# A change to a kernel

A Trainium2 kernel in raw Bass. Each change is traced through the code before it is run; then its result is given, and at the end why.

## The inputs

From the reference program:

~~~python
kernel_name = 'mk_gnn_ffn_d1_gnn_r8_28f693'
~~~

The reference program's inputs, by name, type and shape:

~~~text
x: float32 [6250, 256]
src: int32 [100000]
dst: int32 [100000]
edge_type_500: int32 [100000]
L0_gnn_relation_emb: float32 [500, 256]
L0_gnn_msg_w: float32 [4, 64, 64]
L0_gnn_msg_b: float32 [4, 64]
L0_gnn_upd_w: float32 [4, 64, 64]
L0_gnn_upd_b: float32 [4, 64]
L0_gnn_gate_w: float32 [1, 256]
L0_gnn_gate_b: float32 [1]
L0_ffn_Wr: float32 [256, 8]
L0_ffn_br: float32 [8]
L0_ffn_W1: float32 [8, 256, 256]
L0_ffn_b1: float32 [8, 256]
L0_ffn_g1: float32 [8, 256]
L0_ffn_be1: float32 [8, 256]
L0_ffn_m1: float32 [8, 256]
L0_ffn_v1: float32 [8, 256]
L0_ffn_W2: float32 [8, 256, 256]
L0_ffn_b2: float32 [8, 256]
L0_ffn_g2: float32 [8, 256]
L0_ffn_be2: float32 [8, 256]
L0_ffn_m2: float32 [8, 256]
L0_ffn_v2: float32 [8, 256]
L0_ffn_Wo: float32 [8, 256, 256]
L0_ffn_bo: float32 [8, 256]
~~~

## The kernel

This version passes the check below. Parts that the changes do not touch are left out, as marked.

~~~python
from contextlib import ExitStack
import numpy as np
import concourse.bass as bass
from concourse import mybir
P = 128
D = 256
DX = 260
NE = 8
W = 64
SB = 4
GT = 2
GS = 8
LEAD = 4
LN_EPS = 1e-5
BN_EPS = 1e-3
NEG = ((0, 3), (1, 2), (2, 3))
def sizes(n, e):
    nt = -(-n // P)
    ng = -(-nt // GT)
    nsb = GS * (ng - 2) + GS + LEAD
    assert nt == GT * (ng - 1) + 1 and 0 <= nsb * SB * P - e, (nt, ng, nsb, e)
    return nt, ng, nsb
def build(nc, a, out, n, e, nrel):
    fp32, f32r, i32, bf16 = mybir.dt.float32, mybir.dt.float32r, mybir.dt.int32, mybir.dt.bfloat16
    ALU, ACT, AX = mybir.AluOpType, mybir.ActivationFunctionType, mybir.AxisListType
    NT, NG, NSB = sizes(n, e)
    NB = NSB * SB
    NBI = NB + GS * SB
    NP = NT * P
    RT = nrel // 4
    T = GT * P
    AW = 3 * T
    NW = T // W
    HB = max(h for h in range(1, 17) if NB % (2 * h) == 0)
    ds = bass.ds
    htab = nc.dram_tensor("h_table", [NP, DX], fp32, kind="Internal").ap()
    rtab = nc.dram_tensor("r_table", [nrel + 1, DX], fp32, kind="Internal").ap()
    ctx = ExitStack()
    with ctx:
        def sb(name, shape, dt=fp32):
            return ctx.enter_context(nc.sbuf_tensor(name, shape, dt))
        def sem(name):
            return ctx.enter_context(nc.semaphore(name))
        agg = sb("agg", [P, 3, AW])
# ... lines 45 to 47 left out
        def sb0(name, shape, dt=fp32):
            return early.enter_context(nc.sbuf_tensor(name, shape, dt))
        w1, w2, wo = (sb(x, [P, NE, 2, D]) for x in ("w1", "w2", "wo"))
        H = sb("H", [P, 4, SB * DX])
        R = sb("R", [P, 2, SB * DX])
# ... lines 53 to 57 left out
        S = sb("S", [P, 2, SB, W], f32r)
        Psb = sb("Psb", [W, 2, DX])
# ... lines 60 to 67 left out
        UT = sb("UT", [P, 2, D])
# ... lines 69 to 78 left out
        ident = sb("ident", [P, P])
# ... lines 80 to 124 left out
        ssq = small[:, P + NT:]
        dsr = acc[:, 1, 0:NT]
        hsc = acc[:, 1, 64:64 + NT]
        hbi = acc[:, 1, 128:128 + NT]
        def bank(name):
            return ctx.enter_context(nc.psum_tensor(name, [P, 512], fp32))
        Z = [bank("z0"), bank("z1"), bank("z2")]
        Y = [bank("y0"), bank("y1")]
        PA = bank("pa")
        PT = [bank("pt0"), bank("pt1")]
        ld_idx, ld_dst, ld_rel, ld_cl, ld_bn, ld_ffn = (sem(x) for x in
            ("ld_idx", "ld_dst", "ld_rel", "ld_clifford", "ld_bn", "ld_experts"))
        ld_x = sem("ld_x")
        ld_typ = sem("ld_typ")
        consts, iotas = sem("consts"), sem("iotas")
        bins, oh_lo_done, oh_hi_done, oh_used, deg_done = (sem(x) for x in
            ("bins", "oh_lo_done", "oh_hi_done", "oh_used", "deg_done"))
        stats, ln_var, ln_sd, hscaled, tab_h, tab_r, r_ready, z_ready = (sem(x) for x in
            ("stats", "ln_var", "ln_sd", "hscaled", "tab_h", "tab_r", "r_ready", "z_ready"))
        gsum, gexp, cl_ready, w2_mm, base_mm, base_row, bn_in, bn_sd, ds_in, ds_sd = (sem(x) for x in
            ("gate_sum", "gate_exp", "clifford_ready", "w2_mm", "base_mm", "base_row",
             "bn_in", "bn_sd", "ds_in", "ds_sd"))
        z_dve, flag_in, flag_all, flag_done, tabs = (sem(x) for x in
            ("startup_dve", "flag_in", "flag_all", "flag_done", "tables"))
        act_own, pool_own, z_row = sem("startup_act"), sem("startup_pool"), sem("zero_row")
        HIT = NB // (2 * HB)
        assert HIT * 2 * HB == NB
        XC = 7
        NC = NT // XC if NT % XC == 0 else 1
        XN = NT // NC
        with nc.Block() as block:
            @block.sync
            def _(sp):
                sp.dma_start(src[:, :], a["src"]).then_inc(ld_idx, 16)
                sp.dma_start(dst_i, a["dst"]).then_inc(ld_dst, 16)
                sp.dma_start(rel[0:RT, :, :], a["rel"].rearrange("(k p) d -> p k d", k=4)).then_inc(ld_rel, 16)
                sp.dma_start(gwb[0:RT, :], a["gw"].partition_broadcast(RT)).then_inc(ld_rel, 16)
                sp.dma_start(gbc[0:RT, :], a["gb"].partition_broadcast(RT)).then_inc(ld_rel, 16)
                xv = a["x"].rearrange("(t p) d -> p t d", p=P)
                for c in range(NC):
                    sp.dma_start(xall[:, c * XN:(c + 1) * XN, 0:D], xv[:, c * XN:(c + 1) * XN, :]).then_inc(ld_x, 16)
                sp.dma_start(typ[:, :], a["typ"]).then_inc(ld_typ, 16)
                sp.dma_start(km[:, :, 0:D], a["km"].rearrange("(k p) d -> p k d", p=P)).then_inc(ld_cl, 16)
                sp.dma_start(UT[:, :, :], a["ut"].rearrange("(k p) d -> p k d", p=P)).then_inc(ld_cl, 16)
                sp.dma_start(mb, a["mb"]).then_inc(ld_cl, 16)
                sp.dma_start(ub_all[:, :], a["ub"].partition_broadcast(P)).then_inc(ld_cl, 16)
                sp.dma_start(bn[:, :, :, :], a["bn"]).then_inc(ld_bn, 16)
                sp.dma_start(wr[:, :, :], a["wr"].rearrange("(k p) d -> p k d", p=P)).then_inc(ld_ffn, 16)
                sp.dma_start(br_all[:, :], a["br"].partition_broadcast(P)).then_inc(ld_ffn, 16)
                sp.dma_start(bo, a["bo"]).then_inc(ld_ffn, 16)
                for t, name in ((w1, "w1"), (w2, "w2"), (wo, "wo")):
                    for i in range(NE):
                        sp.dma_start(t[:, i, :, :], a[name][i, :, :].rearrange("(k p) d -> p k d", p=P)).then_inc(ld_ffn, 16)
                sp.wait_ge(r_ready, 1)
                sp.dma_start(rtab[0:nrel, :].rearrange("(k p) c -> p k c", k=4), rext[0:RT, :, :]).then_inc(tab_r, 16)
                sp.wait_ge(z_row, 1)
                sp.dma_start(rtab[nrel:nrel + 1, :], zrow).then_inc(tab_r, 16)
                hv = htab.rearrange("(t p) c -> p t c", p=P)
                for c in range(NC):
                    sp.wait_ge(hscaled, c + 1)
                    sp.dma_start(hv[:, c * XN:(c + 1) * XN, :], xall[:, c * XN:(c + 1) * XN, :]).then_inc(tab_h, 16)
                sp.wait_ge(tab_r, 32)
                sp.wait_ge(tab_h, 16 * NC)
                sp.wait_ge(ld_ffn, 16 * (3 + 3 * NE))
                sp.wait_ge(ld_idx, 16)
                sp.wait_ge(ld_typ, 16)
            @block.gpsimd
            def _(pool):
                pool.iota(iota_f, pattern=[[1, P]], base=0, channel_multiplier=0,
                          allow_small_or_imprecise_dtypes=True).then_inc(iotas, 1)
                pool.iota(iota_cb, pattern=[[1, P], [0, HB]], base=0, channel_multiplier=0,
                          allow_small_or_imprecise_dtypes=True).then_inc(iotas, 1)
                pool.memset(ident[:, :], 0.0).then_inc(pool_own, 1)
                pool.wait_ge(pool_own, 1)
                pool.affine_select(out=ident[:, :], in_=ident[:, :], compare_op=ALU.not_equal, fill=1.0,
                                   base=0, pattern=[[-1, P]], channel_multiplier=1).then_inc(consts, 1)
                pool.memset(xall[:, :, D:DX], 0.0).then_inc(pool_own, 1)
                pool.wait_ge(pool_own, 2)
                pool.memset(xall[:, :, D + 1:D + 2], 1.0).then_inc(consts, 1)
                pool.wait_ge(flag_in, 1)
                pool.partition_all_reduce(flag[:, 1:2], flag[:, 0:1], P, bass.bass_isa.ReduceOp.max).then_inc(flag_all, 1)
            @block.scalar
            def _(act):
                own = [0]
                def link(ins):
                    own[0] += 1
                    ins.then_inc(act_own, 1)
                    act.wait_ge(act_own, own[0])
                act.wait_ge(gsum, 1)
                nc.scalar.activation(egate[0:RT, :], gate[0:RT, :], ACT.Exp, scale=-1.0).then_inc(gexp, 1)
                for c in range(NC):
                    act.wait_ge(ld_x, 16 * NC)
                    for t in range(c * XN, (c + 1) * XN):
                        last = nc.scalar.activation(sq, xall[:, t, 0:D], ACT.Copy, accum_out=ssum[:, t:t + 1])
                        link(last)
                act.mul(mean[:, 0:NT], ssum, -1.0 / D).then_inc(stats, 1)
                act.wait_ge(stats, 1)
                for t in range(NT):
                    link(nc.scalar.activation(sq, xall[:, t, 0:D], ACT.Square, bias=mean[:, t:t + 1],
                                              accum_out=ssq[:, t:t + 1]))
                act.sem_inc(stats, 1)
                act.wait_ge(ln_var, 1)
                nc.scalar.activation(rstd[:, 0:NT], rstd[:, 0:NT], ACT.Sqrt).then_inc(ln_sd, 1)
                act.wait_ge(ds_in, 1)
                nc.scalar.activation(dsr, dsr, ACT.Sqrt).then_inc(ds_sd, 1)
                act.wait_ge(bn_in, 1)
                nc.scalar.activation(bns[:, :, 0, :], bns[:, :, 0, :], ACT.Sqrt).then_inc(bn_sd, 1)
            @block.tensor
            def _(pe):
                pe.wait_ge(oh_lo_done, 1)
                with pe.Fori(0, HIT) as i:
                    for h in range(2):
                        pe.wait_ge(oh_lo_done, i * 2 + h + 2)
                        for b in range(HB):
                            last = pe.matmul(Y[0][:, 0:NT], oh_lo[h][:, :, b], oh_hi[h][:, :, b],
                                             start=False, stop=True, skip_group_check=True)
                        last.then_inc(oh_used, 1)
                pe.wait_ge(base_row, 1)
                pe.matmul(Z[0][:, 0:NSB], ones0, dloc[0:1, 0:NB:SB],
                          start=True, stop=True).then_inc(base_mm, 1)
                pe.wait_ge(cl_ready, 1)
                for m in range(2):
                    for k in range(2):
                        pe.matmul(Z[1][:, m * D:(m + 1) * D], km[:, k, m * P:(m + 1) * P], UT[:, k, :],
                                  start=k == 0, stop=k == 1)
                for k in range(2):
                    last = pe.matmul(Y[1][0:1, 0:D], mb[:, k:k + 1], UT[:, k, :], start=k == 0, stop=k == 1)
                last.then_inc(w2_mm, 1)
            @block.vector
            def _(dve):
                own = [0]
                def link(ins):
                    own[0] += 1
                    ins.then_inc(z_dve, 1)
                    dve.wait_ge(z_dve, own[0])
                v = nc.vector
                dve.wait_ge(ld_rel, 48)
                for k in range(4):
                    link(v.tensor_tensor(rprod[0:RT, :], rel[0:RT, k, :], gwb[0:RT, :], ALU.mult))
                    link(v.reduce_sum(gate[0:RT, k:k + 1], rprod[0:RT, :], AX.X))
                v.tensor_scalar(gate[0:RT, :], gate[0:RT, :], gbc[0:RT, :], None, ALU.add).then_inc(gsum, 1)
                dve.wait_ge(ld_idx, 16)
                dve.wait_ge(iotas, 2)
# ... lines 268 to 290 left out
                dve.wait_ge(ld_bn, 16)
                v.tensor_scalar(bns[:, :, 0, :], bn[:, :, 4, :], BN_EPS, None, ALU.add).then_inc(bn_in, 1)
                dve.wait_ge(ds_sd, 1)
                link(v.reciprocal(dsr, dsr))
# ... lines 295 to 334 left out
                for g in range(NG - 2):
                    lo = (GS * (g + 1) + LEAD - 2) * SB
                    hi = (GS * (g + 2) + LEAD - 2) * SB if g < NG - 3 else NB
                    link(v.memset(tmp[:, lo:hi], float(T * (g + 1))))
                link(v.tensor_tensor(viol, tmp, dloc[:, 0:NB], ALU.subtract))
                link(v.tensor_scalar(col, viol[0:1, 0:NB:SB], -1.0, 0.0, ALU.mult, ALU.max))
                v.tensor_scalar(base_i, col, float(AW - W), None, ALU.min)
                link(v.tensor_scalar(tmp, viol, -1.0, float(W - AW), ALU.mult, ALU.add))
                link(v.tensor_tensor(viol, viol, tmp, ALU.max))
                dve.wait_ge(base_mm, 1)
# ... lines 345 to 348 left out
                link(v.tensor_tensor(viol, viol, tmp, ALU.max))
                link(v.tensor_scalar(tmp, dloc[:, 0:NB], float(1 - W), None, ALU.add))
                link(v.tensor_tensor(viol, viol, tmp, ALU.max))
                v.reduce_max(flag[:, 0:1], viol, AX.X).then_inc(flag_in, 1)
# ... lines 353 to 357 left out
                v.tensor_copy(umb[0:1, :], Y[1][0:1, 0:D])
                v.tensor_copy(sel[:, :], ident[0:2, 1:2])
                dve.wait_ge(tab_h, 16 * NC)
                v.memset(agg[:, :, :], 0.0)
                v.tensor_copy(idx[:, 0, 0, :], src[:, (GS + LEAD + 0 * GS // 2) * SB:(GS + LEAD + 1 * GS // 2) * SB])
                v.tensor_copy(idx[:, 1, 0, :], src[:, (GS + LEAD + 1 * GS // 2) * SB:(GS + LEAD + 2 * GS // 2) * SB])
                dve.wait_ge(ld_typ, 16)
                v.tensor_copy(idx[:, 0, 1, :], typ[:, (GS + LEAD + 0 * GS // 2) * SB:(GS + LEAD + 1 * GS // 2) * SB])
                link(v.tensor_copy(idx[:, 1, 1, :], typ[:, (GS + LEAD + 1 * GS // 2) * SB:(GS + LEAD + 2 * GS // 2) * SB]))
        early.close()
        Xh = sb("Xh", [P, 2, SB * DX], f32r)
        Xl = sb("Xl", [P, 2, SB * DX], f32r)
        hi_done, lo_done = sem("products_hi"), sem("products_lo")
        gath = [sem(f"gathered{i}") for i in range(4)]
        prod, s_ready, mm_done, p_evac, tr_done, added, idx_ok, idx_put = (sem(x) for x in
            ("products", "onehots", "window_sums", "sums_copied", "sums_turned", "sums_added", "idx_used", "idx_put"))
        x_loaded, xg_free, z_full, z_free, y_full, y_free, hg_ready, at_ready = (sem(x) for x in
            ("x_loaded", "xg_free", "z_full", "z_free", "y_full", "y_free", "hg_ready", "at_ready"))
        dd_in, dd_sd, var_in, var_sd, sm_in, sm_exp, wg_ready, wT_ready, out_ready, out_stored = (sem(x) for x in
            ("dd_in", "dd_sd", "var_in", "var_sd", "sm_in", "sm_exp", "wg_ready", "wT_ready", "out_ready", "out_stored"))
        issued, turning, measured = sem("superblocks_issued"), sem("superblocks_turning"), sem("tiles_measured")
        f_own = [sem(f"vector_own{i}") for i in range(4)]
        g_idx, g_gath, g_s, g_mm, g_ev, g_tr, g_add, g_own = (sem(x) for x in
            ("g_idx", "g_gath", "g_s", "g_mm", "g_ev", "g_tr", "g_add", "g_own"))
        ZF = 4 + 4 * NE
        YF = 1 + GT + 1 + GT // 2 * (NE + 2)
        POS = ["A", "B1", "s0", "s2", "s3", "s5", "s6", "s8"]
        assert len(POS) == GS
        HG = GS // 2
        def jn(J, d):
            return J + d
        def wait(eng, s, J, v):
            if isinstance(v, int) and v <= 0:
                return
            eng.wait_ge(s, v)
        def fill_no(J, j, d=0):
            if isinstance(J, int):
                return 128 * ((J + d) // 4 + 1)
            return (J - j) * 32 + 128 * ((j + d) // 4 + 1)
        def sb_pool(pool, J, j, cols):
            wait(pool, lo_done, J, J - 3)
            wait(pool, prod, J, J - 1)
            pool.sem_inc(issued, 1)
            for b in range(SB):
                for tab, dst_, ix in ((rtab, R[:, j % 2, b * DX:(b + 1) * DX], cols(1, b)),
                                      (htab, H[:, j % 4, b * DX:(b + 1) * DX], cols(0, b))):
                    pool.indirect_dma_start(out=dst_, out_offset=None, in_=tab,
                                            in_offset=bass.IndirectOffsetOnAxis(ap=ix, axis=0)).then_inc(gath[j % 4], 16)
        def sb_product(dve, J, j):
            dve.wait_ge(gath[j % 4], fill_no(J, j))
            nc.vector.tensor_tensor(H[:, j % 4, :], H[:, j % 4, :], R[:, j % 2, :], ALU.mult).then_inc(prod, 1)
            wait(dve, mm_done, J, J - 1)
            nc.vector.tensor_tensor(
                S[:, j % 2, :, :], dloc[:, ds(J * SB, SB)].unsqueeze(2).to_broadcast([P, SB, W]),
                iota_w[:, :].unsqueeze(1).to_broadcast([P, SB, W]), ALU.is_equal).then_inc(s_ready, 1)
        def split_hi(act, J, j):
            act.wait_ge(prod, J + 1)
            wait(act, mm_done, J, J - 1)
            nc.scalar.activation(Xh[:, j % 2, :], H[:, j % 4, :], ACT.Copy).then_inc(hi_done, 1)
        def split_lo(dve, J, j):
            dve.wait_ge(hi_done, J + 1)
            nc.vector.tensor_tensor(Xl[:, j % 2, :], H[:, j % 4, :], Xh[:, j % 2, :].bitcast(fp32), ALU.subtract).then_inc(lo_done, 1)
        def sb_add(dve, J, j):
            if isinstance(J, int) and J < 0:
                return
            at = dve.value_load(base_i[0:1, ds(J, 1)], min_val=0, max_val=AW - W)
            wait(dve, added, J, J)
            dve.wait_ge(tr_done, J + 1)
            w_ = aggT[:, :, ds(at, W)]
            nc.vector.tensor_tensor(w_, w_, PT[j % 2][:, 0:2 * W].rearrange("p (k w) -> p k w", k=2), ALU.add)
            c_ = aggC[:, ds(at, W)]
            nc.vector.tensor_tensor(c_, c_, PT[j % 2][0:2, 2 * W:3 * W], ALU.add).then_inc(added, 1)
        def sb_dve(dve, J, j):
            sb_product(dve, J + 1, j + 1)
            sb_add(dve, J - 2, j - 2)
            split_lo(dve, J + 1, j + 1)
        def sb_turn(pe, J, j):
            if isinstance(J, int) and J < 0:
                return
            pe.wait_ge(p_evac, J + 1)
            wait(pe, added, J, J - 1)
            pe.sem_inc(turning, 1)
            for k, (lo, hi) in enumerate(((0, P), (P, D), (D, D + 2))):
                last = pe.transpose(PT[j % 2][0:hi - lo, k * W:(k + 1) * W], Psb[:, j % 2, lo:hi], ident[0:W, 0:W])
            last.then_inc(tr_done, 1)
        def sb_pe(pe, J, j):
            pe.wait_ge(s_ready, J + 1)
            wait(pe, p_evac, J, J)
            pe.wait_ge(lo_done, J + 1)
            for b in range(SB):
                for x in (Xh, Xl):
                    last = pe.matmul(PA[0:W, 0:D + 2], S[:, j % 2, b, :], x[:, j % 2, b * DX:b * DX + D + 2],
                                     start=b == 0 and x is Xh, stop=b == SB - 1 and x is Xl)
            last.then_inc(mm_done, 1)
            sb_turn(pe, J - 1, j - 1)
        def sb_act(act, J, j):
            split_hi(act, J + 1, j + 1)
            act.wait_ge(mm_done, J + 1)
            wait(act, tr_done, J, J - 1)
            nc.scalar.activation(Psb[:, j % 2, 0:D + 2], PA[0:W, 0:D + 2], ACT.Copy).then_inc(p_evac, 1)
        def none(pos):
            pass
        def grp_sp(sp, g, nt, nxt):
            if nxt:
                sp.wait_ge(xg_free, g + 1)
                load_x(sp, g + 1, nxt)
            sp.wait_ge(out_ready, g + 1)
            if isinstance(g, int) and nt < GT:
                rows = n - g * T
                sp.dma_start(out[g * T:n, :], acc[0:rows, 0, :]).then_inc(out_stored, 16)
            else:
                sp.dma_start(out[ds(g * T, T), :].rearrange("(t p) d -> p t d", p=P), acc[:, :, :]).then_inc(out_stored, 16)
        def load_x(sp, g, nt):
            sp.dma_start(xg[:, 0:nt, :], a["x"][ds(g * T, nt * P), :].rearrange("(t p) d -> p t d", p=P)).then_inc(x_loaded, 16)
        class Fill:
            def __init__(self, g, per, banks, first=0):
                assert per % banks == 0
                self.base, self.n, self.banks = g * per, first, banks
            def take(self):
                self.n += 1
                return (self.n - 1) % self.banks, self.base + self.n
        def turn(pe, z, nt, ready):
            pe.wait_ge(hg_ready, ready)
            for k in range(2):
                i, no = z.take()
                pe.wait_ge(z_free, no)
                for t in range(nt):
                    last = pe.transpose(Z[i][:, t * P:(t + 1) * P], hg[:, t, k * P:(k + 1) * P], ident[:, :])
                last.then_inc(z_full, 1)
            return no
        def grp_pe(pe, g, nt, hook, nxt):
            z, y = Fill(g, ZF, 3, 2), Fill(g, YF, 2)
            N = nt * P
            hook("A")
            pe.wait_ge(at_ready, g + 1)
            i, no = y.take()
            pe.wait_ge(y_free, no)
            for t in range(nt):
                last = pe.matmul(Y[i][:, t:t + 1], aC[:, t * P:(t + 1) * P], sel[:, :], start=True, stop=True)
            last.then_inc(y_full, 1)
            hook("B0")
            pe.wait_ge(z_free, z.base + 2 + 3)
            for t in range(nt):
                i, no = y.take()
                pe.wait_ge(y_free, no)
                c = slice(t * P, (t + 1) * P)
                pe.matmul(Y[i][:, 0:D], hT[:, 0, c], UT[:, 0, :], start=True, stop=False)
                pe.matmul(Y[i][:, 0:D], hT[:, 1, c], UT[:, 1, :], start=False, stop=True)
                pe.matmul(Y[i][:, D:2 * D], aT[:, 0, c], W2T[:, 0, :], start=True, stop=False)
                pe.matmul(Y[i][:, D:2 * D], aT[:, 1, c], W2T[:, 1, :], start=False, stop=False)
                pe.matmul(Y[i][:, D:2 * D], aC[:, c], umb[:, :], start=False, stop=True).then_inc(y_full, 1)
            hook("B1")
            zno = turn(pe, z, nt, g * 2 + 2)
            pe.wait_ge(z_free, zno + 3)
            i, no = y.take()
            pe.wait_ge(y_free, no)
            for t in range(nt):
                c = slice(t * P, (t + 1) * P)
                o = Y[i][:, t * NE:(t + 1) * NE]
                pe.matmul(o, hT[:, 0, c], wr[:, 0, :], start=True, stop=False)
                last = pe.matmul(o, hT[:, 1, c], wr[:, 1, :], start=False, stop=True)
            last.then_inc(y_full, 1)
            done1, done2 = {}, {}
            def layer(wt, x, e_, done, need):
                for m in range(2):
                    i, no = z.take()
                    pe.wait_ge(z_free, no)
                    if need is not None and m == 0:
                        pe.wait_ge(z_free, need + 3)
                    for k in range(2):
                        last = pe.matmul(Z[i][:, 0:N], wt[:, e_, k, m * P:(m + 1) * P], x[:, k, 0:N], start=k == 0, stop=k == 1)
                    last.then_inc(z_full, 1)
                    done[e_] = no
            for s in range(NE + 2):
                if s == 2:
                    pe.wait_ge(wg_ready, g + 1)
                    for hf in range((nt + 1) // 2):
                        i, no = y.take()
                        pe.wait_ge(y_free, no)
                        for t in range(2 * hf, min(nt, 2 * hf + 2)):
                            last = pe.transpose(Y[i][0:NE, (t % 2) * P:(t % 2 + 1) * P], wg[:, t, :], ident[:, :])
                        last.then_inc(y_full, 1)
                if s < NE:
                    layer(w1, hT, s, done1, None)
                if 0 < s <= NE:
                    layer(w2, h1[:, (s - 1) % 2, :, :], s - 1, done2, done1[s - 1])
                if s == NE and nxt:
                    turn(pe, z, nxt, g * 2 + 3)
                if s > 1:
                    e_ = s - 2
                    pe.wait_ge(z_free, done2[e_] + 3)
                    for hf in range((nt + 1) // 2):
                        i, no = y.take()
                        pe.wait_ge(y_free, no)
                        for t in range(2 * hf, min(nt, 2 * hf + 2)):
                            for k in range(2):
                                last = pe.matmul(Y[i][:, (t % 2) * D:(t % 2 + 1) * D], h2[:, e_ % 2, k, t * P:(t + 1) * P],
                                                 wo[:, e_, k, :], start=k == 0, stop=k == 1)
                        last.then_inc(y_full, 1)
                hook(f"s{s}")
            pe.wait_ge(wT_ready, g + 1)
            for hf in range((nt + 1) // 2):
                i, no = y.take()
                pe.wait_ge(y_free, no)
                for t in range(2 * hf, min(nt, 2 * hf + 2)):
                    last = pe.matmul(Y[i][:, (t % 2) * D:(t % 2 + 1) * D], wT[:, t * P:(t + 1) * P], bo, start=True, stop=True)
                last.then_inc(y_full, 1)
            assert not nxt or (z.n, y.n) == (ZF + 2, YF), (z.n, y.n)
        def grp_act(act, g, nt, hook, agg_wait, nxt, col0=0):
            z = Fill(g, ZF, 3, 2)
            N = nt * P
            s_ = nc.scalar
            def drain(dst_, f, wide=N):
                i, no = z.take()
                act.wait_ge(z_full, no)
                f(dst_, Z[i][:, 0:wide]).then_inc(z_free, 1)
            def copy(o, i_):
                return s_.activation(o, i_, ACT.Copy)
            act.wait_ge(*agg_wait)
            copy(aT[:, :, 0:N], aggT[:, :, col0:col0 + N])
            copy(aC[:, 0:N], aggC[:, col0:col0 + N]).then_inc(at_ready, 1)
            hook("A")
            act.wait_ge(dd_in, g + 1)
            s_.activation(dd[:, 0:nt], dd[:, 0:nt], ACT.Sqrt).then_inc(dd_sd, 1)
            act.wait_ge(var_in, g + 1)
            s_.activation(rs[:, 0:nt], rs[:, 0:nt], ACT.Sqrt).then_inc(var_sd, 1)
            for k in range(2):
                drain(hT[:, k, 0:N], copy)
            hook("B1")
            act.wait_ge(sm_in, g + 1)
            s_.activation(wg[:, 0:nt, :], wg[:, 0:nt, :], ACT.Exp).then_inc(sm_exp, 1)
            def layer(l, e_, o):
                for m in range(2):
                    c = e_ * 2 + m
                    drain(o[:, m, 0:N], lambda d_, i_: s_.activation(
                        d_, i_, ACT.Relu, bias=bns[:, l, 1, c:c + 1], scale=bns[:, l, 0, c:c + 1]))
            for s in range(NE + 2):
                if s < NE:
                    layer(0, s, h1[:, s % 2, :, :])
                if 0 < s <= NE:
                    layer(1, s - 1, h2[:, (s - 1) % 2, :, :])
                if s == NE and nxt:
                    N = nxt * P
                    for k in range(2):
                        drain(hT[:, k, 0:N], copy, N)
                hook(f"s{s}")
        def norm_x(dve, g, nt, link):
            v = nc.vector
            v.tensor_copy(gm[:, 0, 0:nt], mean[:, ds(g * GT, nt)])
            link(v.tensor_copy(gm[:, 1, 0:nt], rstd[:, ds(g * GT, nt)]))
            dve.wait_ge(x_loaded, g * 16 + 16)
            for t in range(nt):
                last = v.tensor_scalar(hg[:, t, :], xg[:, t, :], gm[:, 0, t:t + 1], gm[:, 1, t:t + 1], ALU.add, ALU.mult)
            last.then_inc(hg_ready, 1)
            dve.wait_ge(hg_ready, g * 2 + 1)
            link(v.tensor_tensor(xg[:, 0:nt, :], xg[:, 0:nt, :], ub_all[:, :].unsqueeze(1).to_broadcast([P, nt, D]), ALU.add))
        def grp_dve(dve, g, nt, hook, own, g0, per, nxt, shift=False):
            y = Fill(g, YF, 2)
            v = nc.vector
            count = [0]
            base = (g - g0) * per
            def mark(ins):
                count[0] += 1
                ins.then_inc(own, 1)
                return count[0]
            def since(c):
                dve.wait_ge(own, base + c)
            def link(ins):
                since(mark(ins))
            def full():
                i, no = y.take()
                dve.wait_ge(y_full, no)
                return Y[i]
            hook("A0")
            if shift:
                dve.wait_ge(at_ready, g + 1)
                link(v.tensor_copy(agg[:, :, 0:T], agg[:, :, T:2 * T]))
                link(v.tensor_copy(agg[:, :, T:2 * T], agg[:, :, 2 * T:3 * T]))
                link(v.memset(agg[:, :, 2 * T:3 * T], 0.0))
            hook("A")
            b = full()
            v.tensor_scalar(dd[:, 0:nt], b[:, 0:nt], 1.0, None, ALU.max).then_inc(dd_in, 1)
            dve.wait_ge(dd_in, g + 1)
            dve.sem_inc(y_free, 1)
            dve.wait_ge(dd_sd, g + 1)
            link(v.reciprocal(dd[:, 0:nt], dd[:, 0:nt]))
            dve.wait_ge(out_stored, g * 16 + 16)
            marks = {}
            for t in range(nt):
                b = full()
                link(v.scalar_tensor_tensor(out=acc[:, t, :], in0=b[:, D:2 * D], scalar=dd[:, t:t + 1], in1=xg[:, t, :],
                                            op0=ALU.mult, op1=ALU.add))
                v.tensor_tensor(acc[:, t, :], acc[:, t, :], b[:, 0:D], ALU.add).then_inc(y_free, 1)
            v.sem_inc(xg_free, 1)
            dve.wait_ge(y_free, y.base + y.n + 2)
            for t in range(nt):
                m_ = mark(v.bn_stats(st[:, t, :], acc[:, t, :]))
            since(m_)
            dve.sem_inc(measured, 1)
            for t in range(nt):
                m_ = mark(v.bn_aggr(mv[:, t, :], st[:, t, :]))
            since(m_)
            v.tensor_scalar(rs[:, 0:nt], mv[:, 0:nt, 1:2].rearrange("p t o -> p (t o)"), LN_EPS, None, ALU.add).then_inc(var_in, 1)
            dve.wait_ge(var_sd, g + 1)
            link(v.reciprocal(rs[:, 0:nt], rs[:, 0:nt]))
            for t in range(nt):
                last = v.tensor_scalar(hg[:, t, :], acc[:, t, :], mv[:, t, 0:1], rs[:, t:t + 1], ALU.subtract, ALU.mult)
            last.then_inc(hg_ready, 1)
            hook("B1")
            b = full()
            lg = b[:, 0:nt * NE].rearrange("p (t e) -> p t e", e=NE)
            link(v.tensor_tensor(wg[:, 0:nt, :], lg, br_all[:, :].unsqueeze(1).to_broadcast([P, nt, NE]), ALU.add))
            dve.sem_inc(y_free, 1)
            link(v.reduce_max(mx[:, 0:nt], wg[:, 0:nt, :], AX.X))
            link(v.tensor_tensor(wg[:, 0:nt, :], wg[:, 0:nt, :], mx[:, 0:nt].unsqueeze(2).to_broadcast([P, nt, NE]), ALU.subtract))
            dve.sem_inc(sm_in, 1)
            dve.wait_ge(sm_exp, g + 1)
            link(v.reduce_sum(mx[:, 0:nt], wg[:, 0:nt, :], AX.X))
# ... lines 676 to 682 left out
            for s in range(NE + 2):
                if s == 2:
                    for hf in range((nt + 1) // 2):
# ... lines 686 to 688 left out
                        last.then_inc(y_free, 1)
                    dve.wait_ge(y_free, y.base + y.n + 2)
                    dve.sem_inc(wT_ready, 1)
                if s > 1:
# ... lines 693 to 707 left out
            for hf in range((nt + 1) // 2):
                b = full()
                w_ = min(nt - 2 * hf, 2) * D
                o = acc[:, 2 * hf:min(nt, 2 * hf + 2), :].rearrange("p t d -> p (t d)")
                v.tensor_tensor(o, o, b[:, 0:w_], ALU.add).then_inc(y_free, 1)
            dve.wait_ge(y_free, y.base + y.n + 2)
            dve.sem_inc(out_ready, 1)
            assert not nxt or count[0] == per, count[0]
        PER = 1 + GT + 2 * GT + 1 + 5 + 2 + GT // 2 * NE
        SCAN = NSB * NW
        def each_group(eng, scan, emit):
            with eng.Fori(0, NG - 2) as g:
                scan(g)
                emit(g, GT, 0, GT)
            for i in range(2):
                scan(NG - 2 + i)
                emit(NG - 2 + i, (GT, 1)[i], 1, (1, 0)[i])
        def branches(eng, fast, general):
            broken = eng.value_load(flag_i[0:1, 0:1], min_val=-NP, max_val=NP)
            with eng.If(broken > 0):
                general()
            with eng.Else():
                fast()
        with nc.Block() as block:
            @block.sync
            def _(sp):
                load_x(sp, 0, GT)
                sp.sem_inc(out_stored, 16)
                with sp.Fori(0, NG - 2) as g:
                    grp_sp(sp, g, GT, GT)
                grp_sp(sp, NG - 2, GT, 1)
                grp_sp(sp, NG - 1, 1, 0)
                sp.wait_ge(out_stored, 16 * NG + 16)
            @block.gpsimd
            def _(pool):
                def fast():
                    for J in range(GS + LEAD):
                        sb_pool(pool, J, J, lambda s, b: (src, typ)[s][:, J * SB + b:J * SB + b + 1])
                    with pool.Fori(1, NG - 1) as k:
                        for j in range(GS):
                            if j % HG == 0:
                                if j == 0:
                                    pool.wait_ge(idx_put, k * 2 - 1)
                                else:
                                    pool.wait_ge(idx_put, k * 2)
                            sb_pool(pool, k * GS + (LEAD + j), j, lambda s, b: idx[:, j // HG, s, (j % HG) * SB + b:(j % HG) * SB + b + 1])
                    sb_pool(pool, NSB, NSB, lambda s, b: (src, typ)[s][:, NSB * SB + b:NSB * SB + b + 1])
                def general():
                    def scan(g):
                        with pool.Fori(0, NSB) as J:
                            pool.wait_ge(g_idx, g * NSB + J + 1)
                            pool.sem_inc(issued, 1)
                            for b in range(SB):
                                for tab, dst_, s in ((rtab, R, 1), (htab, H, 0)):
                                    pool.indirect_dma_start(
                                        out=dst_[:, 0, b * DX:(b + 1) * DX], out_offset=None, in_=tab,
                                        in_offset=bass.IndirectOffsetOnAxis(ap=idx[:, 0, s, b:b + 1], axis=0)).then_inc(g_gath, 16)
                    each_group(pool, scan, lambda g, nt, i, nxt: None)
                branches(pool, fast, general)
            @block.scalar
            def _(act):
                def fast():
                    split_hi(act, 0, 0)
                    for J in range(GS + LEAD):
                        sb_act(act, J, J)
                    with act.Fori(1, NG - 1) as k:
                        hook = lambda p: p in POS and sb_act(act, k * GS + (LEAD + POS.index(p)), POS.index(p))
                        grp_act(act, k - 1, GT, hook, (added, k * GS + (LEAD - 2)), GT)
                    grp_act(act, NG - 2, GT, none, (added, NSB), 1)
                    grp_act(act, NG - 1, 1, none, (added, NSB), 0, T)
                def general():
                    def scan(g):
                        with act.Fori(0, NSB) as J:
                            act.wait_ge(prod, g * NSB + J + 1)
                            nc.scalar.activation(Xh[:, 0, :], H[:, 0, :], ACT.Copy).then_inc(hi_done, 1)
                            with act.Fori(0, NW) as w:
                                act.wait_ge(g_mm, g * SCAN + J * NW + w + 1)
                                nc.scalar.activation(Psb[:, 0, 0:D + 2], PA[0:W, 0:D + 2], ACT.Copy).then_inc(g_ev, 1)
                    each_group(act, scan, lambda g, nt, i, nxt: grp_act(act, g, nt, none, (g_add, g * SCAN + SCAN), nxt))
                z = Fill(0, ZF, 3)
                for k in range(2):
                    i, no = z.take()
                    act.wait_ge(z_full, no)
                    nc.scalar.activation(hT[:, k, :], Z[i][:, 0:T], ACT.Copy).then_inc(z_free, 1)
                branches(act, fast, general)
            @block.tensor
            def _(pe):
                def fast():
                    for J in range(GS + LEAD):
                        sb_pe(pe, J, J)
                    with pe.Fori(1, NG - 1) as k:
                        hook = lambda p: p in POS and sb_pe(pe, k * GS + (LEAD + POS.index(p)), POS.index(p))
                        grp_pe(pe, k - 1, GT, hook, GT)
                    sb_turn(pe, NSB - 1, NSB - 1)
                    grp_pe(pe, NG - 2, GT, none, 1)
                    grp_pe(pe, NG - 1, 1, none, 0)
                def general():
                    def scan(g):
                        with pe.Fori(0, NSB) as J:
                            with pe.Fori(0, NW) as w:
                                at = g * SCAN + J * NW + w + 1
                                pe.wait_ge(g_s, at)
                                for b in range(SB):
                                    for x in (Xh, Xl):
                                        last = pe.matmul(PA[0:W, 0:D + 2], S[:, 0, b, :], x[:, 0, b * DX:b * DX + D + 2],
                                                         start=b == 0 and x is Xh, stop=b == SB - 1 and x is Xl)
                                last.then_inc(g_mm, 1)
                                pe.wait_ge(g_ev, at)
                                pe.sem_inc(turning, 1)
                                for k, (lo, hi) in enumerate(((0, P), (P, D), (D, D + 2))):
                                    last = pe.transpose(PT[0][0:hi - lo, k * W:(k + 1) * W], Psb[:, 0, lo:hi], ident[0:W, 0:W])
                                last.then_inc(g_tr, 1)
                    each_group(pe, scan, lambda g, nt, i, nxt: grp_pe(pe, g, nt, none, nxt))
                turn(pe, Fill(0, ZF, 3), GT, 1)
                branches(pe, fast, general)
            @block.vector
            def _(dve):
                v = nc.vector
                dve.sem_inc(z_free, 3)
                dve.sem_inc(y_free, 2)
                first = [0]
                def link(ins):
                    first[0] += 1
                    ins.then_inc(f_own[3], 1)
                    dve.wait_ge(f_own[3], first[0])
                norm_x(dve, 0, GT, link)
                def fast():
                    dve.sem_inc(idx_put, 2)
                    sb_product(dve, 0, 0)
                    split_lo(dve, 0, 0)
                    for J in range(GS + LEAD):
                        sb_dve(dve, J, J)
                    with dve.Fori(1, NG - 1) as k:
                        def hook(p):
                            if p not in POS:
                                return
                            j = POS.index(p)
                            J = k * GS + (LEAD + j)
                            sb_dve(dve, J, j)
                            if j % HG == HG - 1:
                                hf = j // HG
                                for s, t in enumerate((src, typ)):
                                    last = v.tensor_copy(idx[:, hf, s, :], t[:, ds((k * GS + (LEAD + GS + HG * hf)) * SB, HG * SB)])
                                last.then_inc(idx_put, 1)
                        grp_dve(dve, k - 1, GT, hook, f_own[0], 0, PER + 3, GT, True)
                    sb_add(dve, NSB - 2, NSB - 2)
                    sb_add(dve, NSB - 1, NSB - 1)
                    grp_dve(dve, NG - 2, GT, none, f_own[1], NG - 2, PER, 1)
                    grp_dve(dve, NG - 1, 1, none, f_own[1], NG - 2, PER, 0)
                def general():
                    dl = dloc[:, 0:NB].rearrange("p (s b) -> p s b", b=SB)
                    link(v.tensor_tensor(dl, dl, Z[0][:, 0:NSB].unsqueeze(2).to_broadcast([P, NSB, SB]), ALU.add))
                    def scan(g):
                        with dve.Fori(0, NSB) as J:
                            for s, t in enumerate((src, typ)):
                                last = v.tensor_copy(idx[:, 0, s, 0:SB], t[:, ds(J * SB, SB)])
                            last.then_inc(g_idx, 1)
                            dve.wait_ge(g_gath, (g * NSB + J) * 128 + 128)
                            v.tensor_tensor(H[:, 0, :], H[:, 0, :], R[:, 0, :], ALU.mult).then_inc(prod, 1)
                            dve.wait_ge(hi_done, g * NSB + J + 1)
                            v.tensor_tensor(Xl[:, 0, :], H[:, 0, :], Xh[:, 0, :].bitcast(fp32), ALU.subtract)
                            v.tensor_copy(dwin[:, :], dloc[:, ds(J * SB, SB)]).then_inc(g_own, 1)
                            with dve.Fori(0, NW) as w:
                                at = g * SCAN + J * NW + w + 1
                                dve.wait_ge(g_own, g * (NSB * (NW + 1) + 2) + J * (NW + 1) + w + 1)
                                v.tensor_tensor(S[:, 0, :, :], dwin[:, :].unsqueeze(2).to_broadcast([P, SB, W]),
                                                iota_w[:, :].unsqueeze(1).to_broadcast([P, SB, W]), ALU.is_equal).then_inc(g_s, 1)
                                dve.wait_ge(g_s, at)
                                v.tensor_scalar(dwin[:, :], dwin[:, :], float(-W), None, ALU.add).then_inc(g_own, 1)
                                dve.wait_ge(g_tr, at)
                                w_ = aggT[:, :, ds(w * W, W)]
                                v.tensor_tensor(w_, w_, PT[0][:, 0:2 * W].rearrange("p (k w) -> p k w", k=2), ALU.add)
                                c_ = aggC[:, ds(w * W, W)]
                                v.tensor_tensor(c_, c_, PT[0][0:2, 2 * W:3 * W], ALU.add).then_inc(g_add, 1)
                                dve.wait_ge(g_add, at)
                        v.tensor_scalar(dloc[:, 0:NB], dloc[:, 0:NB], float(-T), None, ALU.add).then_inc(g_own, 1)
                        dve.wait_ge(at_ready, g + 1)
                        v.memset(agg[:, :, :], 0.0).then_inc(g_own, 1)
                        dve.wait_ge(g_own, (g + 1) * (NSB * (NW + 1) + 2))
                    each_group(dve, scan, lambda g, nt, i, nxt: grp_dve(dve, g, nt, none, f_own[i], i * (NG - 2), PER, nxt))
                branches(dve, fast, general)
def layout(x, src, dst, edge_type_500, L0_gnn_relation_emb, L0_gnn_msg_w, L0_gnn_msg_b, L0_gnn_upd_w,
           L0_gnn_upd_b, L0_gnn_gate_w, L0_gnn_gate_b, **f):
    n, e, nrel = x.shape[0], src.shape[0], L0_gnn_relation_emb.shape[0]
    nt, ng, nsb = sizes(n, e)
    nb = nsb * SB
    def cols(v, fill, wide):
        v = np.asarray(v)
        o = np.full(wide * P, fill, v.dtype)
        o[:e] = v
        return np.ascontiguousarray(o.reshape(wide, P).T)
    dst = np.asarray(dst)
    wide = nb + GS * SB
    x = np.asarray(x)
    xp = np.zeros((nt * P, D), x.dtype)
# ... lines 903 to 919 left out
def kernel(**inputs):
    import concourse.bacc as bacc
    from concourse.bass_utils import run_bass_kernel_spmd
    data, n, e, nrel = layout(**inputs)
    nc = bacc.Bacc("TRN2", target_bir_lowering=False, num_devices=1)
    arrays = {f"in_{k}": np.ascontiguousarray(v) for k, v in data.items()}
    aps = {k[3:]: nc.dram_tensor(k, v.shape, mybir.dt.from_np(v.dtype), kind="ExternalInput").ap() for k, v in arrays.items()}
    out = nc.dram_tensor("out", (n, D), mybir.dt.float32, kind="ExternalOutput").ap()
    build(nc, aps, out, n, e, nrel)
    r = run_bass_kernel_spmd(nc, [arrays], core_ids=[0])
    return r.results[0]["out"]
~~~

## The check

Each version is built for the chip and then run in the instruction-level simulator with its race detector on. The run must end, and the outputs must be finite and agree with the reference within bounds. A version can fail by a data race, a semaphore race, a deadlock, NaN or inf, wrong values, a read of memory that it has not written, or a refusal by the build. The simulator fills memory that was never written with NaN and refuses most reads of bytes that still belong to an earlier tile.

## Change 1, to the kernel above

~~~diff
--- before.py
+++ after.py
@@ -128,10 +128,10 @@
         hbi = acc[:, 1, 128:128 + NT]
         def bank(name):
             return ctx.enter_context(nc.psum_tensor(name, [P, 512], fp32))
-        Z = [bank("z0"), bank("z1"), bank("z2")]
+        Z = [bank(f"z{i}") for i in range(4)]
         Y = [bank("y0"), bank("y1")]
         PA = bank("pa")
-        PT = [bank("pt0"), bank("pt1")]
+        PT = bank("pt")
         ld_idx, ld_dst, ld_rel, ld_cl, ld_bn, ld_ffn = (sem(x) for x in
             ("ld_idx", "ld_dst", "ld_rel", "ld_clifford", "ld_bn", "ld_experts"))
         ld_x = sem("ld_x")
@@ -367,6 +367,8 @@
         early.close()
         Xh = sb("Xh", [P, 2, SB * DX], f32r)
         Xl = sb("Xl", [P, 2, SB * DX], f32r)
+        zeros = sb("zeros", [P, 3, T])
+        shifted = sem("sums_shifted")
         hi_done, lo_done = sem("products_hi"), sem("products_lo")
         gath = [sem(f"gathered{i}") for i in range(4)]
         prod, s_ready, mm_done, p_evac, tr_done, added, idx_ok, idx_put = (sem(x) for x in
@@ -424,21 +426,21 @@
             wait(dve, added, J, J)
             dve.wait_ge(tr_done, J + 1)
             w_ = aggT[:, :, ds(at, W)]
-            nc.vector.tensor_tensor(w_, w_, PT[j % 2][:, 0:2 * W].rearrange("p (k w) -> p k w", k=2), ALU.add)
+            nc.vector.tensor_tensor(w_, w_, PT[:, 0:2 * W].rearrange("p (k w) -> p k w", k=2), ALU.add)
             c_ = aggC[:, ds(at, W)]
-            nc.vector.tensor_tensor(c_, c_, PT[j % 2][0:2, 2 * W:3 * W], ALU.add).then_inc(added, 1)
+            nc.vector.tensor_tensor(c_, c_, PT[0:2, 2 * W:3 * W], ALU.add).then_inc(added, 1)
         def sb_dve(dve, J, j):
+            sb_add(dve, J - 2, j - 2)
             sb_product(dve, J + 1, j + 1)
-            sb_add(dve, J - 2, j - 2)
             split_lo(dve, J + 1, j + 1)
         def sb_turn(pe, J, j):
             if isinstance(J, int) and J < 0:
                 return
             pe.wait_ge(p_evac, J + 1)
-            wait(pe, added, J, J - 1)
+            wait(pe, added, J, J)
             pe.sem_inc(turning, 1)
             for k, (lo, hi) in enumerate(((0, P), (P, D), (D, D + 2))):
-                last = pe.transpose(PT[j % 2][0:hi - lo, k * W:(k + 1) * W], Psb[:, j % 2, lo:hi], ident[0:W, 0:W])
+                last = pe.transpose(PT[0:hi - lo, k * W:(k + 1) * W], Psb[:, j % 2, lo:hi], ident[0:W, 0:W])
             last.then_inc(tr_done, 1)
         def sb_pe(pe, J, j):
             pe.wait_ge(s_ready, J + 1)
@@ -486,7 +488,7 @@
                 last.then_inc(z_full, 1)
             return no
         def grp_pe(pe, g, nt, hook, nxt):
-            z, y = Fill(g, ZF, 3, 2), Fill(g, YF, 2)
+            z, y = Fill(g, ZF, 4, 2), Fill(g, YF, 2)
             N = nt * P
             hook("A")
             pe.wait_ge(at_ready, g + 1)
@@ -495,8 +497,7 @@
             for t in range(nt):
                 last = pe.matmul(Y[i][:, t:t + 1], aC[:, t * P:(t + 1) * P], sel[:, :], start=True, stop=True)
             last.then_inc(y_full, 1)
-            hook("B0")
-            pe.wait_ge(z_free, z.base + 2 + 3)
+            pe.wait_ge(z_free, z.base + 2 + 4)
             for t in range(nt):
                 i, no = y.take()
                 pe.wait_ge(y_free, no)
@@ -508,7 +509,7 @@
                 pe.matmul(Y[i][:, D:2 * D], aC[:, c], umb[:, :], start=False, stop=True).then_inc(y_full, 1)
             hook("B1")
             zno = turn(pe, z, nt, g * 2 + 2)
-            pe.wait_ge(z_free, zno + 3)
+            pe.wait_ge(z_free, zno + 4)
             i, no = y.take()
             pe.wait_ge(y_free, no)
             for t in range(nt):
@@ -523,7 +524,7 @@
                     i, no = z.take()
                     pe.wait_ge(z_free, no)
                     if need is not None and m == 0:
-                        pe.wait_ge(z_free, need + 3)
+                        pe.wait_ge(z_free, need + 4)
                     for k in range(2):
                         last = pe.matmul(Z[i][:, 0:N], wt[:, e_, k, m * P:(m + 1) * P], x[:, k, 0:N], start=k == 0, stop=k == 1)
                     last.then_inc(z_full, 1)
@@ -545,7 +546,7 @@
                     turn(pe, z, nxt, g * 2 + 3)
                 if s > 1:
                     e_ = s - 2
-                    pe.wait_ge(z_free, done2[e_] + 3)
+                    pe.wait_ge(z_free, done2[e_] + 4)
                     for hf in range((nt + 1) // 2):
                         i, no = y.take()
                         pe.wait_ge(y_free, no)
@@ -563,8 +564,8 @@
                     last = pe.matmul(Y[i][:, (t % 2) * D:(t % 2 + 1) * D], wT[:, t * P:(t + 1) * P], bo, start=True, stop=True)
                 last.then_inc(y_full, 1)
             assert not nxt or (z.n, y.n) == (ZF + 2, YF), (z.n, y.n)
-        def grp_act(act, g, nt, hook, agg_wait, nxt, col0=0):
-            z = Fill(g, ZF, 3, 2)
+        def grp_act(act, g, nt, hook, agg_wait, nxt, col0=0, shift=False):
+            z = Fill(g, ZF, 4, 2)
             N = nt * P
             s_ = nc.scalar
             def drain(dst_, f, wide=N):
@@ -576,9 +577,16 @@
             act.wait_ge(*agg_wait)
             copy(aT[:, :, 0:N], aggT[:, :, col0:col0 + N])
             copy(aC[:, 0:N], aggC[:, col0:col0 + N]).then_inc(at_ready, 1)
-            hook("A")
+            if shift:
+                act.wait_ge(at_ready, g + 1)
+                copy(agg[:, :, 0:T], agg[:, :, T:2 * T]).then_inc(shifted, 1)
+                act.wait_ge(shifted, g * 3 + 1)
+                copy(agg[:, :, T:2 * T], agg[:, :, 2 * T:3 * T]).then_inc(shifted, 1)
+                act.wait_ge(shifted, g * 3 + 2)
+                copy(agg[:, :, 2 * T:3 * T], zeros[:, :, :]).then_inc(shifted, 1)
             act.wait_ge(dd_in, g + 1)
             s_.activation(dd[:, 0:nt], dd[:, 0:nt], ACT.Sqrt).then_inc(dd_sd, 1)
+            hook("A")
             act.wait_ge(var_in, g + 1)
             s_.activation(rs[:, 0:nt], rs[:, 0:nt], ACT.Sqrt).then_inc(var_sd, 1)
             for k in range(2):
@@ -628,17 +636,13 @@
                 i, no = y.take()
                 dve.wait_ge(y_full, no)
                 return Y[i]
-            hook("A0")
-            if shift:
-                dve.wait_ge(at_ready, g + 1)
-                link(v.tensor_copy(agg[:, :, 0:T], agg[:, :, T:2 * T]))
-                link(v.tensor_copy(agg[:, :, T:2 * T], agg[:, :, 2 * T:3 * T]))
-                link(v.memset(agg[:, :, 2 * T:3 * T], 0.0))
-            hook("A")
             b = full()
             v.tensor_scalar(dd[:, 0:nt], b[:, 0:nt], 1.0, None, ALU.max).then_inc(dd_in, 1)
             dve.wait_ge(dd_in, g + 1)
             dve.sem_inc(y_free, 1)
+            if shift:
+                dve.wait_ge(shifted, g * 3 + 3)
+            hook("A")
             dve.wait_ge(dd_sd, g + 1)
             link(v.reciprocal(dd[:, 0:nt], dd[:, 0:nt]))
             dve.wait_ge(out_stored, g * 16 + 16)
@@ -772,7 +776,7 @@
                         sb_act(act, J, J)
                     with act.Fori(1, NG - 1) as k:
                         hook = lambda p: p in POS and sb_act(act, k * GS + (LEAD + POS.index(p)), POS.index(p))
-                        grp_act(act, k - 1, GT, hook, (added, k * GS + (LEAD - 2)), GT)
+                        grp_act(act, k - 1, GT, hook, (added, k * GS + (LEAD - 2)), GT, 0, True)
                     grp_act(act, NG - 2, GT, none, (added, NSB), 1)
                     grp_act(act, NG - 1, 1, none, (added, NSB), 0, T)
                 def general():
@@ -784,7 +788,7 @@
                                 act.wait_ge(g_mm, g * SCAN + J * NW + w + 1)
                                 nc.scalar.activation(Psb[:, 0, 0:D + 2], PA[0:W, 0:D + 2], ACT.Copy).then_inc(g_ev, 1)
                     each_group(act, scan, lambda g, nt, i, nxt: grp_act(act, g, nt, none, (g_add, g * SCAN + SCAN), nxt))
-                z = Fill(0, ZF, 3)
+                z = Fill(0, ZF, 4)
                 for k in range(2):
                     i, no = z.take()
                     act.wait_ge(z_full, no)
@@ -815,21 +819,22 @@
                                 pe.wait_ge(g_ev, at)
                                 pe.sem_inc(turning, 1)
                                 for k, (lo, hi) in enumerate(((0, P), (P, D), (D, D + 2))):
-                                    last = pe.transpose(PT[0][0:hi - lo, k * W:(k + 1) * W], Psb[:, 0, lo:hi], ident[0:W, 0:W])
+                                    last = pe.transpose(PT[0:hi - lo, k * W:(k + 1) * W], Psb[:, 0, lo:hi], ident[0:W, 0:W])
                                 last.then_inc(g_tr, 1)
                     each_group(pe, scan, lambda g, nt, i, nxt: grp_pe(pe, g, nt, none, nxt))
-                turn(pe, Fill(0, ZF, 3), GT, 1)
+                turn(pe, Fill(0, ZF, 4), GT, 1)
                 branches(pe, fast, general)
             @block.vector
             def _(dve):
                 v = nc.vector
-                dve.sem_inc(z_free, 3)
+                dve.sem_inc(z_free, 4)
                 dve.sem_inc(y_free, 2)
                 first = [0]
                 def link(ins):
                     first[0] += 1
                     ins.then_inc(f_own[3], 1)
                     dve.wait_ge(f_own[3], first[0])
+                link(v.memset(zeros[:, :, :], 0.0))
                 norm_x(dve, 0, GT, link)
                 def fast():
                     dve.sem_inc(idx_put, 2)
@@ -849,7 +854,7 @@
                                 for s, t in enumerate((src, typ)):
                                     last = v.tensor_copy(idx[:, hf, s, :], t[:, ds((k * GS + (LEAD + GS + HG * hf)) * SB, HG * SB)])
                                 last.then_inc(idx_put, 1)
-                        grp_dve(dve, k - 1, GT, hook, f_own[0], 0, PER + 3, GT, True)
+                        grp_dve(dve, k - 1, GT, hook, f_own[0], 0, PER, GT, True)
                     sb_add(dve, NSB - 2, NSB - 2)
                     sb_add(dve, NSB - 1, NSB - 1)
                     grp_dve(dve, NG - 2, GT, none, f_own[1], NG - 2, PER, 1)
@@ -876,9 +881,9 @@
                                 v.tensor_scalar(dwin[:, :], dwin[:, :], float(-W), None, ALU.add).then_inc(g_own, 1)
                                 dve.wait_ge(g_tr, at)
                                 w_ = aggT[:, :, ds(w * W, W)]
-                                v.tensor_tensor(w_, w_, PT[0][:, 0:2 * W].rearrange("p (k w) -> p k w", k=2), ALU.add)
+                                v.tensor_tensor(w_, w_, PT[:, 0:2 * W].rearrange("p (k w) -> p k w", k=2), ALU.add)
                                 c_ = aggC[:, ds(w * W, W)]
-                                v.tensor_tensor(c_, c_, PT[0][0:2, 2 * W:3 * W], ALU.add).then_inc(g_add, 1)
+                                v.tensor_tensor(c_, c_, PT[0:2, 2 * W:3 * W], ALU.add).then_inc(g_add, 1)
                                 dve.wait_ge(g_add, at)
                         v.tensor_scalar(dloc[:, 0:NB], dloc[:, 0:NB], float(-T), None, ALU.add).then_inc(g_own, 1)
                         dve.wait_ge(at_ready, g + 1)
~~~

### Trace

1. The diff, hunk by hunk:
 - Banks: `Z` grows from three to four, and `PT` shrinks from a pair to one tensor.
 - SBUF and semaphores: adds `zeros` [P,3,256] fp32 (3072 bytes per partition) and semaphore `shifted`.
 - `sb_add`: reads the single `PT`. `sb_dve` now adds J-2 before it forms product J+1.
 - `sb_turn`: waits `added` >= J instead of J-1 and writes the single `PT`.
 - `grp_pe`: `Fill` with 4 banks; `hook("B0")` is dropped; the z waits use +4.
 - `grp_act`: 4 banks; new `shift` copies on ScalarE; `hook("A")` moves behind `dd_sd`.
 - `grp_dve`: the shift block and `hook("A0")` go. `hook("A")` moves behind `full()`, `dd_in`, `y_free` and a wait on `shifted`.
 - Callers: `shift=True` for ScalarE, `Fill(0, ZF, 4)`, `z_free` starts at 4, `zeros` is memset, `PER + 3` becomes `PER`, and the general path uses `PT`.

2. PSUM space. Z takes 4 banks, Y 2, PA 1 and PT 1, which is 8. The Trainium skill's PSUM page gives 8 banks of 2 KiB per partition, so this fits exactly. The SBUF total cannot be formed because many allocations are left out. `zeros` is 3 KiB and is allocated after `early.close()`.

3. Z rotation. ZF = 4 + 4*8 = 36 and 36 % 4 = 0, so the assertion in `Fill` holds. Startup takes fills 1 and 2 (banks 0 and 1). Group 0 starts with first=2, so it takes bank 2 with number 3. Group 1 starts at 36+2, and (3-1)%4 is again bank 2. With `z_free` starting at 4, a wait for fill `no` means `no-4` drains, which is the previous use of that bank. A wait for `no + 4` means `no` drains, so the `hT`, `h1` and `h2` reads are ordered behind their copies. This closes.

4. `zeros`. Who writes it before ScalarE reads it? `link(v.memset(zeros[:, :, :], 0.0))` completes before VectorE goes on, since `link` waits on `f_own[3]`. ScalarE's first `split_hi` waits `prod`, which is incremented later on VectorE. The order is transitive. Shapes match: `agg[:, :, 2*T:3*T]` and `zeros` are both [P,3,256]. Both are SBUF operands, which ScalarE may read and write.

5. Shift on ScalarE, first trip k=1, g=0. `act.wait_ge(*agg_wait)` asks for `added` >= 8+2 = 10. The two copies end with `at_ready`, and `act.wait_ge(at_ready, g + 1)` follows. The three shift copies are separated by waits `shifted` >= 1 and >= 2, and VectorE waits for 3. Per group the count rises by 3, matching `g * 3 + 3`. Could an add race with the shift? The next `sb_add` is in hook A, behind `dve.wait_ge(shifted, g * 3 + 3)`, so no add touches `agg` meanwhile. The own count also fits: three links left `grp_dve`, and 3 left `PER + 3`.

6. Single `PT` in the prologue. Can turn J overwrite sums that add J-1 is still reading? `wait(pe, added, J, J)` requires adds 0..J-1 to be complete, so no. Can the prologue progress? VectorE trip J runs `sb_add(J-2)`, then product J+1. TensorE trip J runs the matmuls of J, then `sb_turn(J-1)`, which needs `added` >= J-1, so adds 0..J-2. Add J-2 is issued at the start of VectorE trip J. It needs `tr_done` >= J-1, i.e. turn J-2 from TensorE trip J-1. That turn needs add J-3, from VectorE trip J-1. The chain steps down and closes for J = 0..10, provided that VectorE can enter trip J freely.

7. A correction of scope: step 6 must also be applied to the last prologue trip. At J=11 TensorE runs `sb_turn(10)`, which needs `added` >= 10, i.e. adds 0..9. VectorE trip 11 starts with `sb_add(9)`, so it is met. After the prologue VectorE has done adds 0..9, `added` = 10, and has made products and low parts up to 12.

8. First loop trip, k=1, hook A, J = 8+4 = 12. On TensorE, `grp_pe` still begins with `hook("A")`, and only afterwards come `pe.wait_ge(at_ready, g + 1)` and the count matmul whose `last.then_inc(y_full, 1)` fills Y.
 - `sb_pe(12)` waits `s_ready` >= 13 (met by product 12), `p_evac` >= 12 (ScalarE trip 11) and `lo_done` >= 13 (met). The matmuls run.
 - `sb_turn(11)` waits `p_evac` >= 12 (met), then `wait(pe, added, J, J)`, which is `added` >= 11. The value is 10.

9. Who raises `added` to 11? Only `sb_add(10)`, which is in `sb_dve(12)`, i.e. VectorE's hook A. Is VectorE able to reach it? `grp_dve` for g=0 now begins with `b = full()`, which waits `y_full` >= 1. The printed increments of `y_full` are all in `grp_pe`, the first one after its `hook("A")`. The startup `turn` increments `z_full`, not `y_full`. VectorE therefore waits for TensorE's count matmul, and TensorE waits inside its hook for VectorE's add 10. The cycle is closed.

10. Can another engine break it? ScalarE passes the shift, then stands at `act.wait_ge(dd_in, g + 1)`, which VectorE raises only after `full()`. GpSimd only raises `gath` and `issued`. SyncE waits `xg_free`. None of them touches `added` or `y_full`. The queue cannot help either: the TensorE wait stands before the count matmul in its stream, and the skill's TensorE page has matmuls in program order with only LDWEIGHTS pulled ahead.

11. Did the old order have this cycle? There turn 11 needed `added` >= 10, already met, and VectorE ran hook A before `full()`. The two changes, the stricter wait and the later hook, meet here.

12. Remaining places. The general path has its own `g_tr` and `g_add` handshake with hook `none`, so this cycle is absent from it. It is taken only if `flag_i` is positive; the lines and data that decide this are partly left out. The general path also reads `Z[0][:, 0:NSB]` after the startup `turn` wrote Z[0], which points to the fast path as the one in use when the kernel passes. `hook("B0")` and `hook("A0")` are not in `POS`, so dropping them changes nothing.

13. Weighing. Bank count, z rotation, zero source, shift order and own counts all close. The circular wait at k=1 holds on every schedule of the fast path: TensorE needs `added` 11 with 10 present, VectorE needs `y_full` 1 with 0 present. No race is found before it. The forecast is a hang in the first loop trip; an unseen space limit is the small alternative.

Verdict before the run: it deadlocks (chance of passing: 3 in 100).

### Result

The version deadlocked.

~~~text
DeadlockException: Deadlock detected!
simulate(): machine quiescent with 7 timeline(s) still parked — deadlock:
  Core 0: DVE waits for PE, PE waits for DVE.
  The program has branches, so an instruction said to be still to come may never run.
  Core 0: DVE is stuck at I-5201 (TensorScalarPtr, kernel.py:640): y_full (Sem160) is 0 and must be >= 1. PE I-3404 (Matmult, kernel.py:498) would add 1, but comes 6 instructions after I-3391, where PE is stuck; 40 more instructions would add to it.
  Core 0: PE is stuck at I-3391 (EventSemaphore, just before kernel.py:443): sums_added (Sem153) is 10 and must be >= 11. DVE I-5237 (TensorTensor, kernel.py:431) would add 1, but comes 12 instructions after I-5201, where DVE is stuck; 9 more instructions would add to it.
  Core 0: ACT is stuck at I-1982 (Activation, kernel.py:588): dd_in (Sem164) is 0 and must be >= 1. DVE I-5201 (TensorScalarPtr, kernel.py:640) would add 1, but DVE is stuck at it; 2 more instructions would add to it.
  Core 0: SP is stuck at I-6055 (FusedRegOps, just before kernel.py:473): xg_free (Sem157) is 0 and must be >= 1. DVE I-5294 (EventSemaphore, just before kernel.py:658) would add 1, but comes 30 instructions after I-5201, where DVE is stuck; 2 more instructions would add to it.
  Core 0: PL is stuck at I-1278 (EventSemaphore, just before kernel.py:406): products (Sem148) is 13 and must be >= 14. DVE I-5251 (TensorTensor, kernel.py:410) would add 1, but comes 14 instructions after I-5201, where DVE is stuck; 7 more instructions would add to it.
~~~

## Trying a fix

Steps 8 to 10 found it: PE, stuck at I-3391, wants sums_added 11 with 10, and DVE, stuck at I-5201, wants y_full 1 with 0. A repair must issue the count matmul before TensorE's hook A, since VectorE's hook must stay behind the shift.

~~~diff
--- before.py
+++ after.py
@@ -491,5 +491,4 @@
             z, y = Fill(g, ZF, 4, 2), Fill(g, YF, 2)
             N = nt * P
-            hook("A")
             pe.wait_ge(at_ready, g + 1)
             i, no = y.take()
@@ -498,4 +497,5 @@
                 last = pe.matmul(Y[i][:, t:t + 1], aC[:, t * P:(t + 1) * P], sel[:, :], start=True, stop=True)
             last.then_inc(y_full, 1)
+            hook("A")
             pe.wait_ge(z_free, z.base + 2 + 4)
             for t in range(nt):
~~~

The count matmul needs only at_ready, which ScalarE raises once added is 10, and a free Y bank. VectorE then raises dd_in, waits for the shift and runs add 10, so turn 11 gets its 11. Later hooks pair add J-2 with turn J-1, and turn J-2 is already done. No count or space changes. The main risk is a wait or a hook position in the left-out VectorE lines that the stricter turn now meets. Chance of passing: 87 in 100.

The patched version passed the check.

The run confirms that the cycle is gone and no second fault shows; the patched version was not run on a chip. It cures the fault. It gives up a possible overlap: superblock 12's matmuls can no longer precede `at_ready`. "A repair must issue the count matmul before TensorE's hook A" is too strong: VectorE's hook could stand between the `shifted` wait and `full()`, with ScalarE's hook moved above `dd_in` (argued from the code, not run). The forecast rested in part on VectorE lines that are not printed; for those only the passing run speaks.

## Why change 1 failed

The deciding rule comes from the code: two engines block for good when, in each one's stream, an unmet wait stands before the increment that the other waits for, and nothing else makes either increment. The Trainium skill has matmuls in program order with only LDWEIGHTS pulled ahead, so a chip would hang too (not run). Before the change, turn 11 asked for one add fewer, already made in the prologue, and VectorE ran its hook first.

The trace in hindsight. The forecast was right, and by the real cause; steps 8 and 9 decided it and hold. Step 7's products up to 12 match `products` at 13. Step 12's remark that the startup `turn` writing Z[0] "points to the fast path" was a guess; the message settles it, since TensorE is parked in `sb_turn`, which only the fast path calls. Step 2's open SBUF total rested on left-out allocations; the build went through, so it fitted. The z rotation, zero source and shift order of steps 3 to 5 are kept in the patched version, which passed in the simulator; no run tested them alone.

To carry over. When a hook that holds one engine's half of a handshake moves past a wait, or a double buffer becomes single and its wait grows by one, list for each engine what stands before each wait and increment in the first steady trip, with the counts left by the prologue.
